# A change to a kernel

A Trainium2 kernel in raw Bass. Each change is traced through the code before it is run; then its result is given, and at the end why.

## The inputs

From the reference program:

~~~python
kernel_name = 'mk_lm_tower_d2_tok_ids768_r4_d96c30'
~~~

The reference program's inputs, by name, type and shape:

~~~text
x: int32 [16, 256]
L0_tok_embedding: float32 [8000, 192]
L0_tok_pos_enc: float32 [256, 192]
L0_tok_ln_g: float32 [4, 192]
L0_tok_ln_b: float32 [4, 192]
L0_tok_Win: float32 [4, 384, 192]
L0_tok_b_in: float32 [4, 384]
L0_tok_convw: float32 [4, 192, 4]
L0_tok_convb: float32 [4, 192]
L0_tok_Wd: float32 [4, 192, 192]
L0_tok_bd: float32 [4, 192]
L0_tok_WB: float32 [4, 192, 192]
L0_tok_bB: float32 [4, 192]
L0_tok_WC: float32 [4, 192, 192]
L0_tok_bC: float32 [4, 192]
L0_tok_Wout: float32 [4, 192, 192]
L0_tok_bout: float32 [4, 192]
L0_attn_Wq: float32 [192, 768]
L0_attn_Wk: float32 [192, 768]
L0_attn_Wv: float32 [192, 384]
L0_attn_Wg: float32 [192, 384]
L0_attn_Wo: float32 [384, 192]
L0_attn_gn_weight: float32 [384]
L0_attn_gn_bias: float32 [384]
L0_ffn_slots: float32 [64, 192]
L0_ffn_scale: float32 [64]
L0_ffn_fc1_weight: float32 [64, 192, 768]
L0_ffn_fc1_bias: float32 [64, 768]
L0_ffn_fc2_weight: float32 [64, 768, 192]
L0_ffn_fc2_bias: float32 [64, 192]
L0_ffn_norm_weight: float32 [192]
L1_attn_qkv_w: float32 [576, 192]
L1_attn_qkv_b: float32 [576]
L1_attn_qkv_B: float32 [576, 192]
L1_attn_proj_w: float32 [192, 192]
L1_attn_proj_b: float32 [192]
L1_attn_proj_B: float32 [192, 192]
L1_ffn_fc1_w: float32 [768, 192]
L1_ffn_fc1_b: float32 [768]
L1_ffn_fc2_w: float32 [192, 768]
L1_ffn_fc2_b: float32 [192]
L1_ffn_gate_pair: float32 [6, 2, 192]
L1_ffn_atom_in_w: float32 [5, 768, 192]
L1_ffn_atom_in_b: float32 [5, 768]
L1_ffn_atom_out_w: float32 [5, 192, 768]
L1_ffn_atom_out_b: float32 [5, 192]
L1_ffn_balance_bias: float32 [6, 2]
~~~

## The kernel

This version passes the check below. Parts that the changes do not touch are left out, as marked.

~~~python
from contextlib import ExitStack
import concourse.bass as bass
import numpy as np
from concourse import mybir
F32 = mybir.dt.float32
I32 = mybir.dt.int32
ALU = mybir.AluOpType
ACT = mybir.ActivationFunctionType
AX_X = mybir.AxisListType.X
P = 128
B, S, D = 16, 256, 192
V = 8000
# ... lines 13 to 34 left out
UN = GB * QG
# ... lines 36 to 40 left out
def build(nc, A, out, slot_out):
    ctx = ExitStack()
    with ctx:
# ... lines 44 to 64 left out
        arena = sb("arena", [P, 16384])
# ... lines 66 to 236 left out
        s_zp = sem("zbc_in_psum")
        s_ze = sem("zbc_evacuated")
        s_reset = sem("decay_reset")
        s_inp = sem("scan_input_ready")
        s_scan = sem("scan_done")
        s_hc = sem("hc_ready")
        s_conv = sem("conv_step")
# ... lines 244 to 542 left out
        def _(pool):
# ... lines 544 to 565 left out
            def step(j, par, on):
                if 2 in on:
# ... lines 568 to 572 left out
                if -2 in on:
# ... lines 574 to 591 left out
                        if h == 1 and prev:
                            pool.wait_ge(s_gn, GN_STEPS * (g - 1) + GN_VAR)
                            pool.tensor_tensor(grs, gvar, mhalf[:, 0:2 * NCH], ALU.pow).then_inc(s_grs, 1)
                        if h == 4 and not (isinstance(g, int) and g == NG - 1):
                            ln_rstd(pool, NT + g + 1)
                else:
                    pool.wait_ge(s_gn, GN_STEPS * (g - 1) + GN_VAR)
                    pool.tensor_tensor(grs, gvar, mhalf[:, 0:2 * NCH], ALU.pow).then_inc(s_grs, 1)
            run_groups(pool, ret)
            def mix(i, par, cur, prev):
                if cur:
                    ln_rstd(pool, Q_MIX + i)
                    pool.wait_ge(s_n2c, i + 1)
                    pool.tensor_tensor(rn, n2c, mhalf[:, 0:GT], ALU.pow).then_inc(s_rn, 1)
            run_mix(mix)(pool)
            def add_bias(g, q0, bias, done):
                pool.wait_ge(s_xn, GT * (q0 + g + 1))
                xg = X[:, bass.ds(g * GT, GT), :]
                pool.tensor_tensor(xg, xg, bias.rearrange("p (o d) -> p o d", o=1).broadcast_to((P, GT, D)),
                                   ALU.add).then_inc(done, 1)
            def separate_keys(U, u, par, keys_out):
                b, c = u // QG, u % QG
                first = c * HG % TH
                pool.wait_ge(s_je, keys_out)
                wait(pool, s_p1, HG * (U - 1))
                k = qkT[par][QC + c * HG // TH][:, b * S:(b + 1) * S]
                pool.tensor_tensor(kd[u % 2], k.rearrange("p (o s) -> p o s", o=1).broadcast_to((QT, HG, S)),
                                   own_rows[:, first:first + HG].rearrange("p (h o) -> p h o", o=1)
                                   .broadcast_to((QT, HG, S)), ALU.mult).then_inc(s_kd, 1)
            def att(g, par, base, jobs):
                for u in range(UN):
                    U = UN * g + u
                    if u + 1 < UN:
                        separate_keys(U + 1, u + 1, par, base)
                    elif (UN - 2, 0) in jobs:
                        separate_keys(U + 1, 0, 1 - par, base + jobs[UN - 2, 0][2] + 1)
                    pool.wait_ge(s_rd, U + 1)
                    pr = probs[u % 2].rearrange("p h n s -> p (h n) s")
                    pool.tensor_tensor(pr, pr, rden1[u % 2].rearrange("p (a o) -> p a o", o=1).broadcast_to((P, HG * 2, S)),
                                       ALU.mult).then_inc(s_pn, 1)
                    if u == 2 and (UN - 1, 1) in jobs:
                        ln_rstd(pool, Q_ATT + g + 2)
                    if u == 4 and (UN - 1, 1) in jobs:
                        add_bias(g + 2, Q_ATT, pb1, s_pb)
            pool.wait_ge(s_aw, AW)
            for g in range(2):
                ln_rstd(pool, Q_ATT + g)
                add_bias(g, Q_ATT, pb1, s_pb)
            separate_keys(0, 0, 0, 2 + 2 * QC)
            run_attention(pool, att)
            for g in range(2):
                ln_rstd(pool, Q_FFN + g)
                if g == 0:
                    pool.wait_ge(s_fw, FW)
                    pool.wait_ge(s_clsg, 16 * NCLS)
                add_bias(g, Q_FFN, b2f, s_b2f)
            for n, sl in enumerate((slice(0, 1), slice(1, 4))):
                pool.wait_ge(s_cls, (CLS_VAR, CLS_NORMS)[n])
                pool.tensor_tensor(crs[:, sl], cpw[:, sl], mhalf[0:CT_N, sl], ALU.pow).then_inc(s_crs, 1)
            with pool.Fori(2, NG) as g:
                ln_rstd(pool, Q_FFN + g)
                add_bias(g, Q_FFN, b2f, s_b2f)
        @block.vector
        def _(dve):
            dve.wait_ge(s_idx, 16)
            dve.tensor_scalar(tok_neg[:, :], tok_i[:, :], 0.0, float(V), ALU.is_lt, ALU.mult).then_inc(s_fix, 1)
            dve.wait_ge(s_fix, 1)
            dve.tensor_tensor(tok_fix[:, :], tok_neg[:, :], tok_i[:, :], ALU.add).then_inc(s_fix, 1)
            dve.wait_ge(s_fix, 2)
            dve.tensor_scalar(tok_neg[:, :], tok_fix[:, :], float(V - 1), 0.0, ALU.min, ALU.max).then_inc(s_fix, 1)
            dve.wait_ge(s_fix, 3)
            dve.tensor_copy(tok_fix[:, :], tok_neg[:, :]).then_inc(s_fix, 1)
            for u in upad:
                dve.memset(u[:, :, :, 0:TAPS - 1], 0.0).then_inc(s_pads, 1)
            dve.wait_ge(s_vec, 32)
            dve.tensor_scalar(vec[:, :, V_NBD:V_NBD + 2], vec[:, :, V_BD:V_BD + 2], -1.0, None,
                              ALU.mult).then_inc(s_nbd, 1)
            dve.wait_ge(s_sw, 32)
            dve.wait_ge(s_slq, 1)
            dve.tensor_scalar(sln2[:, 0:1], sln2[:, 0:1], 1e-10, None, ALU.max).then_inc(s_sl, 1)
# ... lines 672 to 685 stand in the diff
                dve.wait_ge(s_ze, 6 * j + 6)
                dve.wait_ge(s_hsum, j)
                dve.tensor_tensor(hc, hs, Cs, ALU.mult).then_inc(s_hc, 1)
            def conv_part(j, par):
                lay = j // NG
                def col(c):
                    return vec[:, bass.ds(lay, 1), c:c + 1].rearrange("p a b -> p (a b)")
                dve.wait_ge(s_uve, 4 * j + 2)
                dve.wait_ge(s_zp, 6 * j)
                ucv = [uc[:, k, :].rearrange("p (b t) -> p b t", b=GB) for k in range(2)]
                u = upad[par]
                for k in range(2):
                    dve.tensor_scalar(ucv[k], u[:, k, :, 3:3 + S], col(V_CW + 2 * 3 + k), col(V_CB + k),
                                      ALU.mult, ALU.add).then_inc(s_conv, 1)
                for n, tap in enumerate((2, 1, 0)):
                    for k in range(2):
                        dve.wait_ge(s_conv, 8 * j + 2 * n + k + 1)
                        dve.scalar_tensor_tensor(ucv[k], u[:, k, :, tap:tap + S], col(V_CW + 2 * tap + k), ucv[k],
                                                 ALU.mult, ALU.add).then_inc(s_conv, 1)
            def residual_part(j):
                dve.wait_ge(s_yp, j + 1)
                dve.reduce_sum(ysum, banks[:, 0, 0:GT * HD].rearrange("p (t d) -> p t d", t=GT), AX_X).then_inc(s_ysum, 1)
                dve.wait_ge(s_ysum, j + 1)
                dve.wait_ge(s_wop, j + 1)
                dve.wait_ge(s_bout, j + 1)
                for i in range(GT):
                    xt = X[:, bass.ds(j % NG * GT + i, 1), :].rearrange("p a d -> p (a d)")
                    dve.scalar_tensor_tensor(xt, banks[:, 2 + i // 2, (i % 2) * D:(i % 2 + 1) * D],
# ... lines 714 to 722 stand in the diff
                if -2 in on:
                    q = j + 2
                    if isinstance(q, int) and q < NG:
                        dve.wait_ge(s_gath[q], 16 * GT)
                        for b in range(GB):
                            xb = X[:, q * GT + 2 * b:q * GT + 2 * b + 2, :]
                            dve.tensor_tensor(xb, xb, pos[:, :, :], ALU.add).then_inc(s_emb, 1)
                        dve.wait_ge(s_emb, (q + 1) * GB)
                    else:
                        dve.wait_ge(s_res, (q - NG + 1) * GT)
                    ln_stats(dve, q, q % NG * GT)
                    ln_apply(dve, q, q % NG * GT)
                if isinstance(j, int) and j + 2 == NT:
                    dve.wait_ge(s_res, (NT - NG + 1) * GT)
                    ln_stats(dve, NT, 0)
                    ln_apply(dve, NT, 0)
            run_tok(dve, step)
            def rotary(g, h, w):
                n = 12 * g + 2 * h + w
                head = H0 * g + h
                dst = qk[w][h % 2]
                ps = banks[:, 2 + w, :]
                dve.wait_ge(s_qkp, n + 1)
                if not isinstance(g, int) or head >= 2:
                    dve.wait_ge(s_sp, 2 * (head - 1))
                if not isinstance(g, int) or n >= 2:
                    dve.wait_ge(s_radd, n - 1)
                def v(x):
                    return x.rearrange("p (b t) -> p b t", b=GB)
                def tab(x):
                    return x.rearrange("p (o t) -> p o t", o=1).broadcast_to((x.shape[0], GB, S))
                dve.tensor_tensor(v(dst), v(ps), tab(rot_cos[w]), ALU.mult).then_inc(s_rot, 1)
                for lo, hi in ((0, 64), (64, 0)):
                    dve.tensor_tensor(v(swp[w][lo:lo + 64, :]), v(ps[hi:hi + 64, :]), tab(rot_sin[w][hi:hi + 64, :]),
                                      ALU.mult).then_inc(s_rot, 1)
            def apply_mask(g, h):
                head = H0 * g + h
                for b in range(GB):
                    dve.wait_ge(s_sp, 2 * head + b + 1)
                    if not isinstance(g, int) or head >= 2:
                        dve.wait_ge(s_pv, head - 1)
                    dve.tensor_tensor(pm[h % 2][:, b, :], banks[:, 6 + b, 0:MW], mask[:, h, :],
                                      ALU.mult).then_inc(s_pm, 1)
            def gn_stats(g):
                base = GN_STEPS * g
                for c in range(NCH):
                    for b in range(GB):
                        dve.wait_ge(s_oT, NCH * g + c + 1)
                        dve.bn_stats(gst[:, 2 * c + b, :], oT[:, c, b * S:(b + 1) * S]).then_inc(s_gn, 1)
                dve.wait_ge(s_gn, base + 6)
                dve.memset(wait_slot[:, :], 0.0)
                for n in range(2 * NCH):
                    dve.bn_aggr(gmv[:, n, :], gst[:, n, :]).then_inc(s_gn, 1)
                dve.wait_ge(s_gn, base + 12)
                dve.tensor_tensor(gmsq, gmv[:, :, 0], gmv[:, :, 0], ALU.mult).then_inc(s_gn, 1)
                dve.wait_ge(s_gn, base + 13)
                dve.tensor_tensor(gmv[:, :, 1], gmv[:, :, 1], gmsq, ALU.add).then_inc(s_gn, 1)
            def gn_var(g):
                base = GN_STEPS * g + 14
                dve.wait_ge(s_gstat, g + 1)
                dve.tensor_copy(gs, banks[:, 0, 400:400 + 4 * NCH].rearrange("p (n s) -> p n s", s=2)).then_inc(s_gn, 1)
                dve.wait_ge(s_gn, base + 1)
                dve.tensor_tensor(gmsq, gs[:, :, 0], gs[:, :, 0], ALU.mult).then_inc(s_gn, 1)
                dve.wait_ge(s_gn, base + 2)
                dve.scalar_tensor_tensor(gvar, gs[:, :, 1], EPS, gmsq, ALU.add, ALU.subtract).then_inc(s_gn, 1)
            def gn_apply(g):
                base = GN_STEPS * g + GN_VAR
                def pair(x):
                    return x.rearrange("p (c b) -> p c b", b=GB)
                def per_c(x):
                    return x.rearrange("p (c o) -> p c o", o=1).broadcast_to((P, NCH, GB))
                dve.wait_ge(s_grs, g + 1)
                dve.tensor_tensor(pair(gsc), pair(grs), per_c(gnw), ALU.mult).then_inc(s_gn, 1)
                dve.wait_ge(s_gn, base + 1)
                dve.tensor_tensor(gmb, gs[:, :, 0], gsc, ALU.mult).then_inc(s_gn, 1)
                dve.wait_ge(s_gn, base + 2)
                dve.tensor_tensor(pair(gbi), per_c(gnb), pair(gmb), ALU.subtract).then_inc(s_gn, 1)
                dve.wait_ge(s_gn, base + 3)
                wait(dve, s_rop, g)
                for c in range(NCH):
# ... lines 803 to 1079 left out
        def _(act):
# ... lines 1081 to 1089 left out
            def step(j, par, on):
                if 0 in on:
# ... lines 1092 to 1104 left out
                if -1 in on:
# ... lines 1106 to 1111 left out
                if 1 in on:
                    q = j - 1
                    for n, (dst, c, free) in enumerate(((dec, V_NBD, s_scan), (Bs, V_BB, s_inp), (Cs, V_BC, s_hc))):
# ... lines 1115 to 1304 left out
        def _(pe):
# ... lines 1306 to 1338 left out
            def zbc_part(j, uv_between, between):
                pe.wait_ge(s_wzbc, (j // NG + 1) * 16)
                pe.wait_ge(s_conv, 8 * j + 8)
                for c in range(6):
                    if c == 2:
                        between()
# ... lines 1345 to 1352 left out
            def step(j, par, on):
                if 2 in on:
                    wo_part(j - 2, par)
                if 0 in on:
                    uv_part(j)
                if -1 in on:
                    wait(pe, s_ysum, j - 2)
                    transpose_group(pe, j + 1)
                def y_between():
                    if 2 in on:
                        y_part(j - 2, -1 in on)
                if 1 in on:
                    zbc_part(j - 1, 0 in on, y_between)
# ... lines 1366 to 1636 left out
            last = UN * NG
            transpose_probs(last - 1, 1)
            values_out(last - 2, UN - 2, 1)
            values_out(last - 1, UN - 1, 1)
# ... lines 1641 to 1753 left out
    data.update(rq=rows(r["Wq"], HD), rk=rows(r["Wk"], HD), rv=rows(r["Wv"], HD), rg=rows(r["Wg"], HD),
                ro=rows(r["Wo"], P), gnw=r["gn_weight"].reshape(NCH, P).T, gnb=r["gn_bias"].reshape(NCH, P).T,
                **retention_tables())
    f = {k[len("L0_ffn_"):]: v for k, v in a.items() if k.startswith("L0_ffn_")}
    data.update(slots=f["slots"], slot_scale=f["scale"][:, None], normw=f["norm_weight"], b2=f["fc2_bias"],
                b1=f["fc1_bias"].reshape(SLOTS, FC, P).transpose(2, 0, 1),
                fc1=f["fc1_weight"].reshape(SLOTS, 2, HD, FF).transpose(0, 2, 1, 3),
                fc2=f["fc2_weight"].reshape(SLOTS, FC, P, D).transpose(0, 2, 1, 3))
# ... lines 1762 to 1764 left out
    data.update(wqk=halves(np.concatenate([wq, wk])), wv1=halves(wv), wp1=halves(m["proj_w"]),
                qkb=np.concatenate([bq, bk]).reshape(2 * QC, QT).T, vb1=bv, pb1=m["proj_b"])
    e = {k[len("L1_ffn_"):]: v for k, v in a.items() if k.startswith("L1_ffn_")}
    data.update(w1f=halves(e["fc1_w"]), w2f=rows(e["fc2_w"].T, P), b1f=e["fc1_b"].reshape(FC, P).T, b2f=e["fc2_b"],
                atom_in=halves(e["atom_in_w"]),
                atom_out=e["atom_out_w"].transpose(0, 2, 1).reshape(NATOMS, FC, P, D).transpose(0, 2, 1, 3),
                atom_b1=e["atom_in_b"].reshape(NATOMS, FC, P).transpose(2, 0, 1),
                atom_b2=e["atom_out_b"].reshape(NATOMS, 2, HD).transpose(2, 0, 1),
                gates=np.repeat(e["gate_pair"], B, axis=0), balance=np.repeat(e["balance_bias"], B, axis=0))
# ... lines 1774 to 1782 left out
~~~

## The check

Each version is built for the chip and then run in the instruction-level simulator with its race detector on. The run must end, and the outputs must be finite and agree with the reference within bounds. A version can fail by a data race, a semaphore race, a deadlock, NaN or inf, wrong values, a read of memory that it has not written, or a refusal by the build. The simulator fills memory that was never written with NaN and refuses most reads of bytes that still belong to an earlier tile. The race detector takes semaphore waits and drains, with what follows from them, as order. Queue order serves between TensorE's matmuls and transposes, except in the row-tile case below; on another engine it does not order a compute instruction's write after an earlier compute instruction's read, whatever the distance. It also counts as data races, when nothing orders them, two engines on one PSUM bank and 32-partition quadrant, reads included; two matmuls from different row tiles of one tiling mode into one bank and quadrant; and two Pool instructions in which different Q7 cores both read or both write the same 16 partitions, the cores being counted from each operand's start partition. A wait on an engine's compute instruction covers its earlier compute instructions. Most reads of SBUF or PSUM bytes last written under another tensor's name are refused, padding included.

## Change 1, to the kernel above

~~~diff
--- before.py
+++ after.py
@@ -672,14 +672,15 @@
             dve.wait_ge(s_slr, 1)
             dve.tensor_scalar(slots, slots, sln2[:, 1:2], slot_scale, ALU.mult, ALU.mult).then_inc(s_sl, 1)
             dve.wait_ge(s_pos, 16)
-            def scan_part(j):
+            def scan_part(j, between):
                 dve.wait_ge(s_ze, 6 * j + 2)
                 d4 = dec.rearrange("p k (b t) -> p (k b) t", b=GB)
                 dve.memset(d4[:, :, 0:1], 0.0).then_inc(s_reset, 1)
                 dve.wait_ge(s_ze, 6 * j + 4)
                 dve.tensor_tensor(inp, Bs, uc, ALU.mult).then_inc(s_inp, 1)
+                dve.wait_ge(s_inp, j + 1)
+                between()
                 dve.wait_ge(s_reset, j + 1)
-                dve.wait_ge(s_inp, j + 1)
                 dve.tensor_tensor_scan(hs.rearrange("p k n -> p (k n)"), dec.rearrange("p k n -> p (k n)"),
                                        inp.rearrange("p k n -> p (k n)"), 0.0, ALU.mult, ALU.add).then_inc(s_scan, 1)
                 dve.wait_ge(s_scan, j + 1)
@@ -714,9 +715,13 @@
                                              ysum[:, i:i + 1], xt,
                                              ALU.mult, ALU.add).then_inc(s_res, 1)
             def step(j, par, on):
+                last = {1, 2} <= on and 0 not in on
+                def convolve():
+                    if last:
+                        conv_part(j - 1, 1 - par)
                 if 2 in on:
-                    scan_part(j - 2)
-                if 1 in on:
+                    scan_part(j - 2, convolve)
+                if 1 in on and not last:
                     conv_part(j - 1, 1 - par)
                 if 2 in on:
                     residual_part(j - 2)
~~~

### Trace

1. The hunks, in order.
   - Hunk 1: `scan_part` takes `between`. `dve.wait_ge(s_inp, j + 1)` moves above the `s_reset` wait, and `between()` runs after it, ahead of the scan. Touched: `inp`, `uc`, `dec`, `hs`, `s_inp`, `s_reset`.
   - Hunk 2: `step` computes `last = {1, 2} <= on and 0 not in on`. `convolve` runs `conv_part(j - 1, 1 - par)` inside the scan when `last` holds, and the later call is skipped then. Touched: `uc`, `upad`, `s_conv`, `s_uve`, `s_zp`.

2. Which trips change? With stage 0 live (first trips and the middle), `last` is False. `convolve` does nothing and the old call stands, so only the two waits swap. Both waits still precede the scan, and both increments come from earlier Vector instructions, so the swap is harmless. With only stage 2 left, there is no convolution. One draining step, j = NT, has stages 1 and 2 without 0: scan NT-2, convolution NT-1. The convolution still runs once per group, so `s_conv` gets its 8 increments in the same order.

3. Does the early convolution destroy `uc` before `inp` has read it? `dve.tensor_tensor(inp, Bs, uc, ALU.mult).then_inc(s_inp, 1)` raises `s_inp` to NT-1. The wait `s_inp >= (NT-2)+1 = NT-1` stands before `between()`. The Trainium skill's VectorE page says the drain between Vector instructions does not make a same-engine read-after-write safe; here, for a write after a read, there is a real wait, and it precedes the first write of `ucv`. Moving that wait was necessary, and the diff moves it.

4. Does TensorE still read `uc` of group NT-2? `conv_part(NT-1)` waits `s_zp >= 6*(NT-1)`, which is all six products of groups 0 to NT-2. That wait travels inside `conv_part`, so the z/B/C matmuls have finished before the overwrite. Previously the scan's tail waited `s_ze >= 6*(NT-2)+6`, the same number for the evacuations, but the input hazard needs only `s_zp`.

5. Can the hoisted waits deadlock? `s_zp >= 6*(NT-1)` comes from `zbc_part(NT-2)`, issued by TensorE in step NT-1, with `y_part(NT-3)` between its products. The latter uses `hc` of NT-3, made by Vector in step NT-1. ScalarE's list pairs `dec`, `Bs`, `Cs` with `s_scan`, `s_inp`, `s_hc` as the releases of the previous group; those are for NT-3 and are already given. `s_uve >= 4*(NT-1)+2` concerns the u values of step NT-1. None of these needs scan NT-2. No cycle shows.

6. What comes after the convolution? The scan reads `inp` and `dec`, and the convolution writes neither name. `s_reset >= NT-1` is still waited after the memset. `s_scan`, `s_ze >= 6*(NT-1)`, `s_hsum >= NT-2` and `hc` follow as before. Could `uc` share bytes with `hs` or `hc`? In unchanged steps the convolution directly follows the `hc` instruction with no `s_hc` or `s_hsum` wait for that group, so such sharing would already be a race there. The allocations are left out, but that sequence argues against it.

7. The convolution's own chain: the first writes overwrite group NT-2, which is covered by the `s_conv` to TensorE to `s_zp` path. Each tap waits `8*(NT-1) + 2*n + k + 1` before updating the half it names. `s_conv` has one incrementing engine in unchanged order, so the thresholds keep their meaning. Operands, shapes and quadrants are the old ones.

8. Does TensorE lose an order by getting `s_conv >= 8*NT` sooner? Before, that wait carried the scan's `s_ze >= 6*(NT-1)`, which proved that the banks of zbc NT-2 had been evacuated. Now `zbc_part(NT-1)` may start earlier. Its bank waits lie in lines 1345 to 1352, left out, so the printed lines do not settle whether `s_ze` is waited on there. Products 0 and 1 precede `between()`, whose `y_part(NT-2)` comes after `hc`; `residual_part` waits `s_yp`, so that crossing resolves.

9. Forecast: the riskiest access is the early write of `uc`, closed by the moved `s_inp` wait and by `s_zp >= 6*j`. The left-out TensorE bank waits and the type of `on` (a set is needed for `<=`) leave some doubt, but no printed line shows a fault. The change is expected to pass.

Verdict before the run: it passes the check (chance of passing: 80 in 100).

### Result

The version passed the check.

## Why change 1 passed

A near version failed with a data race:

~~~text
RaceCondition: Single-core race (core 0)
WRITE(arena) without proper synchronization with prior op READ(arena) which is DVE instruction #1007, but this WRITE is only synchronized with DVE instructions through #1001.
Prior Instruction I-2107 : DVE TensorTensor wait:S[zbc_evacuated]>=184 out=[dt.float32@arena_set+8216:[[16384, 96], [1, 1024]]] in=[dt.float32@arena_set+6168:[[16384, 96], [1, 1024]], dt.float32@arena_set+2072:[[16384, 96], [1, 1024]]] op=AluOpType.mult  update:S[scan_input_ready]++1
[cut]
~~~

From that version to this one:

~~~diff
--- before.py
+++ after.py
@@ -679,7 +679,7 @@
                 dve.wait_ge(s_ze, 6 * j + 4)
                 dve.tensor_tensor(inp, Bs, uc, ALU.mult).then_inc(s_inp, 1)
+                dve.wait_ge(s_inp, j + 1)
                 between()
                 dve.wait_ge(s_reset, j + 1)
-                dve.wait_ge(s_inp, j + 1)
                 dve.tensor_tensor_scan(hs.rearrange("p k n -> p (k n)"), dec.rearrange("p k n -> p (k n)"),
                                        inp.rearrange("p k n -> p (k n)"), 0.0, ALU.mult, ALU.add).then_inc(s_scan, 1)
~~~

The riskiest point is that the convolution of group j+1 now overwrites `uc` right behind the product that reads it, `dve.tensor_tensor(inp, Bs, uc, ALU.mult).then_inc(s_inp, 1)`. The line that keeps it right is `dve.wait_ge(s_inp, j + 1)`, moved above `between()`.

In the near version that wait stood after `between()`. Its message names a Vector TensorTensor mult that updates `scan_input_ready`, which is the `inp` product, as the earlier reader of `arena`, and says that the later write is synchronized only through instruction #1001, not #1007. Its wait value of 184 is 6·30 + 4, so j is 30. The write is not named; it is likely the first `dve.tensor_scalar(ucv[k], ...)` of `conv_part`. The waits there, on `s_uve` and `s_zp`, do not cover the product.

The deciding rule is the check's own: on an engine other than TensorE, queue order does not order a compute instruction's write after an earlier compute instruction's read. The message applies it. In the kernel before the change, the convolution came after the whole scan, so the same `s_inp` wait already stood ahead of it. TensorE's reads of the old `uc` are closed by `dve.wait_ge(s_zp, 6 * j)` inside `conv_part`.

On a chip. No chip run of this version is shown, and a pass in the simulator leaves that open.

The trace in hindsight. The forecast was right. Step 3 decided it, by naming the write after the read on `uc` and the moved wait; step 4 closed TensorE's reads. 

Step 5 rested partly on a guess about ScalarE's release waits, step 6 on unseen allocations, and step 8 on the bank waits left out of `zbc_part`. The pass settles these for the simulator: no deadlock, no overlap of `uc` with `hs` or `hc` that races, and no unordered bank reuse when `s_conv` rises earlier.

To carry over. When a block that overwrites a buffer is moved up behind a Vector instruction that reads the buffer, check that a wait that covers that reader (on its own semaphore, on that of a later compute instruction of the engine, or on one raised by another engine after it has waited for one of these) or an explicit drain stands before the block, since queue order on that engine does not count.
